# A change to a kernel

A Trainium2 kernel in Tile. Each change is traced through the code before it is run; then its result is given, and at the end why.

## The inputs

From the reference program:

~~~python
kernel_name = 'mk_gnn_resnorm_d1_gnn_r8_23a17b'
~~~

The reference program's inputs, by name, type and shape:

~~~text
x: float32 [12500, 160]
src: int32 [400000]
dst: int32 [400000]
edge_attr_4: float32 [400000, 4]
edge_attr_64: float32 [400000, 64]
node_vec1: float32 [12500, 1]
L0_gnn_lin1_ws: float32 [64, 64]
L0_gnn_lin1_wv: float32 [32, 32]
L0_gnn_fc_w1: float32 [64, 64]
L0_gnn_fc_w2: float32 [64, 224]
L0_gnn_sc_ws: float32 [64, 96]
L0_gnn_sc_wv: float32 [32, 32]
L0_gnn_lin2_ws: float32 [96, 96]
L0_gnn_lin2_wv: float32 [128, 32]
~~~

## The kernel

This version passes the check below.

~~~python
import math
from contextlib import ExitStack
import concourse.bass as bass
import concourse.tile as tile
from concourse import mybir
from concourse.bass import ds
from concourse.masks import make_identity
from concourse._compat import with_exitstack
F32 = mybir.dt.float32
I32 = mybir.dt.int32
I16 = mybir.dt.int16
BF16 = mybir.dt.bfloat16
AF = mybir.ActivationFunctionType
OP = mybir.AluOpType
AX = mybir.AxisListType
ENG = mybir.EngineType
PSUM = bass.MemoryType.PSUM
P = 128
S = 64
V = 32
V3 = 3 * V
D = S + V3
TB = 5
BG = 25
EG = BG * TB * P
BT = 3
EB = BT * P
W = 16
Q = 4
KB = 4
SIDE = KB * BT
CT = 2 * SIDE
AHEAD = 3 * CT
NF = 4
MARGIN = 128
NO = 16
NWT = 224
NPR = 2 * S + 3 * V3
ROWS = 4 * W
CYC = [(i, (i + 1) % 3, (i + 2) % 3) for i in range(3)]
PIECE = {k: n for n, k in enumerate(
    ("w2a", "w2b", "D0", "D1", "D2", "C0", "C1", "C2", "w1a", "w1b", "B0", "B1", "B2"))}
@with_exitstack
def gnn_kernel(
    ctx: ExitStack,
    tc: tile.TileContext,
    x,
    xs_t,
    xv_t,
    attr,
    src,
    dst,
    dst_b,
    ea,
    es_t,
    lin1_ws,
    lin1_wv,
    fc_w1,
    fc_w2,
    sc_ws,
    sc_wv,
    lin2_ws,
    lin2_wv,
    out,
):
    nc = tc.nc
    N = x.shape[0]
    NT = attr.shape[1]
    NP = NT * P
    G = src.shape[0]
    GT = src.shape[2]
    TT = G * GT
    NB = -(-TT // BT)
    RATE = round(N / NB)
    assert NP >= N - 1 + W
    consts = ctx.enter_context(tc.tile_pool(name="consts", bufs=1))
    dram = ctx.enter_context(tc.tile_pool(name="dram", bufs=1, space=bass.MemoryType.DRAM))
    h_tab = dram.tile([N, D], F32, name="h_tab")
    bounds = dram.tile([1, NB], I32, name="bounds")
    of_tile = dram.tile([1, NB * BT], I32, name="of_tile")
    least = dram.tile([1, 1], I32, name="least")
    in_order = ctx.enter_context(ExitStack())
    in_order.enter_context(tc.manual_schedule(
        engines={ENG.PE, ENG.DVE, ENG.Activation, ENG.Pool, ENG.SP}))
    rel = consts.tile([P, TT], I16, name="rel")
    rows = consts.tile([1, NB], I32, name="rows")
    early = consts.tile([1, 1], F32, name="early")
    zero = consts.tile([P, 1], F32, name="zero")
    nc.vector.memset(zero, 0.0)
    ones = consts.tile([1, P], F32, name="ones")
    nc.vector.memset(ones, 1.0)
    again = consts.tile([1, 1], I32, name="again")
    redo = consts.tile([1, 1], I32, name="redo")
    loads = ctx.enter_context(tc.tile_pool(name="loads", bufs=2))
    ends = ctx.enter_context(ExitStack())
    ends_pool = ends.enter_context(tc.tile_pool(name="ends", bufs=1))
    def quads(halves):
        out = []
        for t in range(0, max(halves), 2):
            out.append([(half, u) for u in range(t, t + 2) for half in range(2) if u < halves[half]])
        return out
    chunks = [(c, (SIDE, SIDE)) for c in range(0, TT - CT + 1, CT)]
    left = len(chunks) * CT
    if left < TT:
        assert BT <= TT - left < 2 * BT
        chunks.append((left, (BT, TT - left - BT)))
    def tile_of(c, half, u):
        t0, halves = chunks[c]
        return t0 + half * halves[0] + u
    steps = []
    for c, (_, halves) in enumerate(chunks):
        for i, slots in enumerate(quads(halves)):
            steps.append((c, i, [(tile_of(c, half, u), half, u) for half, u in slots]))
    slot_of = {}
    for _, _, tiles in steps:
        for t, _, _ in tiles:
            slot_of[t] = len(slot_of)
    aheads = {}
    def ahead(t):
        a0 = t // AHEAD * AHEAD
        if a0 not in aheads:
            n = min(AHEAD, TT - a0)
            idx = loads.tile([P, AHEAD], I32, name="idx")
            eat = loads.tile([P, AHEAD, 4], F32, name="eat")
            k = 0
            while k < n:
                g, u = divmod(a0 + k, GT)
                m = min(n - k, GT - u)
                nc.sync.dma_start(idx[:, k:k + m], src[g][:, u:u + m])
                nc.sync.dma_start(eat[:, k:k + m].rearrange("p t k -> p (t k)"),
                                  ea[g].rearrange("p t k -> p (t k)")[:, 4 * u:4 * (u + m)])
                k += m
            aheads[a0] = a0, idx, eat
        return aheads[a0]
    def index(t):
        a0, idx, _ = ahead(t)
        return idx[:, t - a0:t - a0 + 1]
    def by_slots(out, of, n, f):
        m = n // CT
        for u in range(SIDE if m else 0):
            o, i = out[:, 2 * u:2 * u + 1], of[:, u:u + 1]
            f(bass.AP(tensor=o.tensor, offset=o.offset,
                      ap=[o.ap[0], [CT * o.ap[1][0], m], [o.ap[1][0], 2], *o.ap[2:]]),
              bass.AP(tensor=i.tensor, offset=i.offset,
                      ap=[i.ap[0], [CT * i.ap[1][0], m], [SIDE * i.ap[1][0], 2], *i.ap[2:]]),
              u // BT, m)
        return m * CT
    def blocks_of(j):
        c, k = divmod(j, KB)
        n = -(-chunks[c][1][0] // BT)
        return 2 * KB * c + k, 2 * KB * c + n + k
    def in_pairs(a):
        return a.rearrange("o (c k h) -> o h c k", k=KB, h=2)
    def behind(ins, mark):
        if mark is not None:
            tc.add_manual_dep(ins.ins, mark.ins.name, mybir.DependencyInfo(
                mybir.DependencyClass.Sync, mybir.DependencyReason.DATA), reason="order")
    ess = {}
    def load_chunk(c, queue=nc.sync, mark=None):
        if c in ess:
            return
        t0, halves = chunks[c]
        es = ess[c] = loads.tile([2 * S, SIDE * P], F32, name="es")
        for half, n in enumerate(halves):
            to = es[half * S:(half + 1) * S]
            e0 = (t0 + half * halves[0]) * P
            ins = queue.dma_start(to[:, :n * P], es_t[:, e0:e0 + n * P])
            behind(ins, mark)
    ident = consts.tile([P, P], F32, name="ident")
    make_identity(nc, ident)
    iota_i = consts.tile([P, W], I32, name="iota_i")
    nc.gpsimd.iota(iota_i, pattern=[[1, W]], base=0, channel_multiplier=0)
    eps = consts.tile([P, 1], F32, name="eps")
    nc.vector.memset(eps, 1e-5)
    w1 = consts.tile([2 * S, 2 * S], F32, name="w1")
    nc.vector.memset(w1, 0.0)
    w2 = consts.tile([2 * S, 2, NWT], F32, name="w2")
    nc.vector.memset(w2, 0.0)
    l2 = consts.tile([P, 11, V3], F32, name="l2")
    nc.vector.memset(l2, 0.0)
    share = ends_pool.tile([1, NB], I32, name="share")
    even = NB // (2 * KB) * 2 * KB
    nc.gpsimd.iota(share[:, :even], pattern=[[2 * KB * RATE, even // (2 * KB)], [RATE, KB], [KB * RATE, 2]],
                   base=0, channel_multiplier=0)
    nc.gpsimd.iota(share[:, even:], pattern=[[RATE, NB - even]], base=even * RATE, channel_multiplier=0)
    U = 4
    dt = ends_pool.tile([P, TT], I32, name="dt")
    lo = ends_pool.tile([P, NB], F32, name="lo")
    CH = 4 * U * P
    starts = list(range(0, N, CH))
    with tc.tile_pool(name="nodes", bufs=len(starts)) as nodes, tc.tile_pool(
        name="nodes_ps", bufs=6, space=PSUM
    ) as nps, tc.tile_pool(name="z_ps", bufs=2, space=PSUM) as zps:
        loaded = []
        def load(c0):
            cn = min(CH, N - c0)
            quarters = 4 if cn == CH else 1
            assert quarters == 4 or cn <= U * P
            xa = nodes.tile([P, CH], F32, name="xa")
            nc.sync.dma_start(xa[:S, :cn], xs_t[:, c0:c0 + cn])
            nc.sync.dma_start(xa[S:, :cn], xv_t[:2 * V, c0:c0 + cn])
            xz = nodes.tile([P, U * P], F32, name="xz")
            cq = cn // quarters
            z = xv_t[2 * V:, c0:c0 + cq]
            if quarters == 4:
                nc.sync.dma_start(xz[:, :cq], bass.AP(tensor=z.tensor, offset=z.offset,
                                                      ap=[[z.ap[0][0], V], [cq, 4], [1, cq]]))
            else:
                nc.sync.dma_start(xz[S:S + V, :cq], z)
            loaded.append((c0, cn, quarters, cq, xa, xz))
        load(starts[0])
        at = consts.tile([P, NT], F32, name="at")
        nc.scalar.dma_start(at, attr)
        l1 = consts.tile([P, P], F32, name="l1")
        nc.vector.memset(l1, 0.0)
        nc.scalar.dma_start(l1[:S, :S], lin1_ws)
        for i in range(2):
            r = slice(S + i * V, S + (i + 1) * V)
            nc.scalar.dma_start(l1[r, r], lin1_wv)
        scales = [(l1[:S], 1.0 / math.sqrt(S)), (l1[S:], 1.0 / math.sqrt(V))]
        def scale():
            for m, by in scales:
                nc.vector.tensor_scalar_mul(m, m, by)
            scales.clear()
        def block_diagonal(name, w, n, scale, queue=nc.scalar):
            k = w.shape[0]
            m = consts.tile([n * k, n * k], F32, name=name)
            nc.vector.memset(m, 0.0)
            for i in range(n):
                queue.dma_start(m[i * k:(i + 1) * k, i * k:(i + 1) * k], w)
            if scale != 1.0:
                scales.append((m, scale))
            return m
        l1z = consts.tile([P, P], F32, name="l1z")
        nc.vector.memset(l1z, 0.0)
        for q in range(4):
            nc.scalar.dma_start(l1z[q:q + 4 * V - 3:4, q * V:(q + 1) * V], lin1_wv)
        scales.append((l1z, 1.0 / math.sqrt(V)))
        for m, by in scales:
            nc.scalar.mul(m, m, by)
        scales.clear()
        nc.scalar.dma_start(dt[0:1], dst[0:1])
        for c0 in starts[1:]:
            load(c0)
        index(0)
        raw = ends_pool.tile([2 * S, NWT], F32, name="raw")
        for half in range(2):
            r = slice(half * S, (half + 1) * S)
            nc.sync.dma_start(w1[r, r], fc_w1)
            nc.sync.dma_start(raw[r], fc_w2)
        def bases():
            firsts = dt[0:1, 0:(even - 1) * BT + 1:BT].rearrange("o (c h k) -> o h c k", k=KB, h=2)
            for half in range(2):
                nc.vector.tensor_copy(in_pairs(rows[:, :even])[:, half], firsts[:, half])
            nc.vector.tensor_copy(rows[:, even:], dt[0:1, even * BT:(NB - 1) * BT + 1:BT])
            base_f = ends_pool.tile([1, NB], F32, name="base_f")
            nc.vector.tensor_copy(base_f, rows)
            for b0 in range(0, NB, U * P):
                b1 = min(NB, b0 + U * P)
                ps = nps.tile([P, U, P], F32, name="hp").rearrange("p u c -> p (u c)")
                nc.tensor.matmul(ps[:, :b1 - b0], ones, base_f[:, b0:b1], start=True, stop=True)
                nc.scalar.copy(lo[:, b0:b1], ps[:, :b1 - b0])
            nc.vector.tensor_sub(share, rows, share)
            nc.vector.tensor_reduce(early, share, AX.X, OP.min)
            nc.vector.tensor_scalar(early, early, -float(MARGIN), None, op0=OP.is_lt)
        for c0, cn, quarters, cq, xa, xz in loaded:
            if c0 == 3 * CH:
                bases()
            ht = nodes.tile([P, 4 * U, D], F32, name="ht", bufs=3)
            nt = -(-cn // P)
            first = c0 // P
            full = cn // P
            for t0 in range(0, nt, U):
                ps = nps.tile([P, U, P], F32, name="hp")
                for t in range(t0, min(t0 + U, nt)):
                    n = min(P, cn - t * P)
                    nc.tensor.matmul(ps[:n, t - t0], xa[:, t * P:t * P + n], l1,
                                     start=True, stop=True)
                k = min(U, full - t0)
                nc.vector.tensor_mul(
                    ht[:, t0:t0 + k, :P], ps[:, :k],
                    at[:, first + t0:first + t0 + k, None].to_broadcast([P, k, P]))
                if t0 + k < nt <= t0 + U:
                    n = cn - full * P
                    nc.vector.tensor_scalar(ht[:n, full, :P], ps[:n, full - t0],
                                            at[:n, first + full:first + full + 1], None, op0=OP.mult)
            pz = zps.tile([P, U, 4, V], F32, name="pz")
            r = slice(0, P) if quarters == 4 else slice(S, S + V)
            by = l1z if quarters == 4 else l1[r, r]
            for u in range(-(-cq // P)):
                n = min(P, cq - u * P)
                nc.tensor.matmul(pz[:n, u, :quarters].rearrange("p q c -> p (q c)"),
                                 xz[r, u * P:u * P + n], by, start=True, stop=True)
            if quarters == 4:
                nc.vector.tensor_mul(
                    ht[:, :, P:].rearrange("p (q u) c -> p u q c", q=4), pz,
                    at[:, first:first + 4 * U].rearrange("p (q u) -> p u q", q=4)[:, :, :, None]
                    .to_broadcast([P, U, 4, V]))
            else:
                nc.vector.tensor_mul(ht[:, :full, P:], pz[:, :full, 0],
                                     at[:, first:first + full, None].to_broadcast([P, full, V]))
            if cn > full * P:
                n = cn - full * P
                nc.vector.tensor_scalar(ht[:n, full, P:], pz[:n, full, 0],
                                        at[:n, first + full:first + full + 1], None, op0=OP.mult)
            nc.gpsimd.dma_start(
                h_tab[c0:c0 + full * P, :].rearrange("(q p) d -> p q d", p=P), ht[:, :full])
            if cn > full * P:
                nc.sync.dma_start(h_tab[c0 + full * P:c0 + cn, :], ht[:n, full])
    load_chunk(0, nc.gpsimd)
    nc.gpsimd.dma_start(dt, dst)
    iota = consts.tile([P, W], F32, name="iota")
    nc.vector.tensor_copy(iota, iota_i)
    for half in range(2):
        r = slice(half * S, (half + 1) * S)
        at_c = 0
        for a, b in ((64, 128), (0, 64), (192, 224), (160, 192), (128, 160)):
            nc.vector.tensor_scalar_mul(w2[r, half, at_c:at_c + b - a], raw[r, a:b], 1.0 / math.sqrt(64))
            at_c += b - a
    scs = consts.tile([S, V3], F32, name="scs")
    nc.sync.dma_start(scs, sc_ws)
    scv = block_diagonal("scv", sc_wv, 3, 1.0 / math.sqrt(V), nc.sync)
    al_s = 0.25 / math.sqrt(96)
    al_v = 0.25 / math.sqrt(128)
    maps = [("s", 0, ("w1a", "w1b"), lin2_ws, 0, 0, al_s)]
    maps += [("v", 0, (f"B{i}",), lin2_wv, S, i * V, al_v) for i in range(3)]
    for i, j, l in CYC:
        maps += [("s", 1 + i, (f"C{i}",), lin2_ws, S, 0, al_s / math.sqrt(3)),
                 ("v", 1 + i, ("w2a", "w2b"), lin2_wv, 0, i * V, al_v),
                 ("v", 1 + i, (f"D{j}",), lin2_wv, S + V, l * V, -al_v / math.sqrt(2)),
                 ("v", 1 + i, (f"D{l}",), lin2_wv, S + V, j * V, al_v / math.sqrt(2))]
    terms = {}
    for to, part, pieces, w, r0, c0, by in maps:
        for k, piece in enumerate(pieces):
            four, at_p = divmod(PIECE[piece], 4)
            if four == 3:
                at_p = 3 - (len(PIECE) - 1) % 4 + at_p
            m = terms.setdefault((to, part, four), len(terms))
            at_r = at_p * V
            r = l2[at_r:at_r + V, m, c0:c0 + w.shape[1]]
            nc.sync.dma_start(r, w[r0 + k * V:r0 + (k + 1) * V])
            scales.append((r, by))
    assert len(terms) == 11
    scales.append((scs, 1.0 / math.sqrt(S)))
    def relative(out, of, b0, m):
        l = lo[:, 2 * b0:2 * b0 + 1]
        nc.vector.tensor_tensor(
            out, of, bass.AP(tensor=l.tensor, offset=l.offset,
                             ap=[l.ap[0], [2 * KB * l.ap[1][0], m], [l.ap[1][0], 2]]), op=OP.subtract)
    for t in range(by_slots(rel, dt, TT, relative), TT):
        nc.vector.tensor_tensor(rel[:, slot_of[t]:slot_of[t] + 1], dt[:, t:t + 1],
                                lo[:, t // BT:t // BT + 1], op=OP.subtract)
    scale()
    ends.close()
    in_order.close()
    sums = ctx.enter_context(tc.tile_pool(name="sums", bufs=1))
    acc = sums.tile([V3, 2, NP], F32, name="acc")
    ZP = 16
    assert NP % ZP == 0
    def clear(k):
        c = slice(k * (NP // ZP), (k + 1) * (NP // ZP))
        nc.scalar.copy(acc[:, :, c], zero[:V3, :, None].to_broadcast([V3, 2, NP // ZP]))
    class Banks:
        def __init__(self, pool, name, cols, bufs):
            self.tiles = [pool.tile([P, cols], F32, name=f"{name}{k}") for k in range(bufs)]
            self.next = 0
        def tile(self, shape, dtype, name, tag=None):
            t = self.tiles[self.next]
            self.next = (self.next + 1) % len(self.tiles)
            flat = t[:shape[0], :math.prod(shape[1:])]
            names = "abc"[:len(shape) - 1]
            return flat.rearrange(f"p ({' '.join(names)}) -> p {' '.join(names)}",
                                  **dict(zip(names[1:], shape[2:])))
    def hidden(pool, psum, es, halves, t0, n, later=None):
        ph = psum.tile([2 * S, Q * P], F32, name="ph", tag="misc")
        hid = pool.tile([2 * S, Q * P], F32, name="hid")
        ends = [max(0, min(n, m - t0)) for m in halves]
        assert ends[0] >= ends[1]
        for k, c0, c1 in ((2 * S, 0, ends[1]), (S, ends[1], ends[0])):
            if c1 > c0:
                c = slice(c0 * P, c1 * P)
                nc.tensor.matmul(ph[:k, c], w1[:k, :k], es[:k, t0 * P + c0 * P:t0 * P + c1 * P],
                                 start=True, stop=True)
                def activate(k=k, c=c):
                    return nc.scalar.activation(hid[:k, c], ph[:k, c], AF.Silu,
                                                scale=1.0 / math.sqrt(64))
                if later is None:
                    activate()
                else:
                    later.append(activate)
        return hid
    def gather(pool, idx):
        hg = pool.tile([P, Q, D], F32, name="hg")
        for t, i in enumerate(idx):
            nc.gpsimd.indirect_dma_start(
                out=hg[:, t, :], out_offset=None, in_=h_tab,
                in_offset=bass.IndirectOffsetOnAxis(ap=i, axis=0))
        return hg
    def weights(psum, hid, slots):
        pw = psum.tile([P, Q, 256], F32, name="pw")
        n = len(slots)
        for t in range(0, n, 2):
            half, c = slots[t]
            m = min(2, n - t)
            assert half == 0 and all(slots[t + k] == (k, c) for k in range(m))
            last = nc.tensor.matmul(pw[:, t:t + m, :NWT], hid[:m * S, c * P:(c + 1) * P],
                                    w2[:m * S, :m], start=True, stop=True)
        return pw, last
    def products(pool, pw, hg, n, between=None):
        pr = pool.tile([P, Q, NPR], F32, name="pr", bufs=3)
        full = pr[:, :n, PIECE["w2a"] * V:]
        two = bass.AP(tensor=full.tensor, offset=full.offset,
                      ap=[full.ap[0], full.ap[1], [(PIECE["w1a"] - PIECE["w2a"]) * V, 2], [1, S]])
        nc.vector.tensor_mul(
            two,
            pw[:, :n, :2 * S].rearrange("p t (k c) -> p t k c", k=2),
            hg[:, :n, None, :S].to_broadcast([P, n, 2, S]))
        if between:
            between.pop(0)()
        for k, first in enumerate(("D0", "C0", "B0")):
            first = PIECE[first] * V
            nc.vector.tensor_mul(
                pr[:, :n, first:first + V3].rearrange("p t (i c) -> p t i c", i=3),
                pw[:, :n, None, 2 * S + k * V:2 * S + (k + 1) * V].to_broadcast([P, n, 3, V]),
                hg[:, :n, S:].rearrange("p t (i c) -> p t i c", i=3))
            if between:
                between.pop(0)()
        return pr
    def select(pool, r, e):
        oh = pool.tile([P, W], F32, name="oh")
        nc.vector.tensor_tensor(oh, r.to_broadcast([P, W]), iota, op=OP.is_equal)
        sel = pool.tile([P, 1, 4, W], F32, name="sel1")
        nc.vector.tensor_mul(sel, oh[:, None, None, :].to_broadcast([P, 1, 4, W]),
                             e[:, None, :, None].to_broadcast([P, 1, 4, W]))
        return sel
    sorted_eat = {}
    def by_slot(t):
        a0, _, eat = ahead(t)
        if a0 not in sorted_eat:
            n = min(AHEAD, TT - a0)
            eas = loads.tile([P, AHEAD, 4], F32, name="eas")
            m = n // CT
            for u in range(0, SIDE if m else 0, 2):
                o, i = eas[:, 2 * u:2 * u + 1], eat[:, u:u + 1]
                nc.scalar.copy(
                    bass.AP(tensor=o.tensor, offset=o.offset,
                            ap=[o.ap[0], [4 * CT, m], [8, 2], [4, 2], [1, 4]]),
                    bass.AP(tensor=i.tensor, offset=i.offset,
                            ap=[i.ap[0], [4 * CT, m], [4, 2], [4 * SIDE, 2], [1, 4]]))
            m *= CT
            for k in range(m, n):
                o = slot_of[a0 + k] - a0
                nc.scalar.copy(eas[:, o], eat[:, k])
            sorted_eat[a0] = eas
        return sorted_eat[a0]
    def select_quad(pool, tiles):
        n = len(tiles)
        t0 = slot_of[tiles[0][0]]
        u = t0 % AHEAD
        oh = pool.tile([P, Q, W], F32, name="oh4")[:, :n]
        nc.vector.tensor_tensor(oh, rel[:, t0:t0 + n, None].to_broadcast([P, n, W]),
                                iota[:, None, :].to_broadcast([P, n, W]), op=OP.is_equal)
        sel = pool.tile([P, Q, 4, W], F32, name="sel", bufs=3)
        nc.vector.tensor_mul(
            sel[:, :n], oh[:, :, None, :].to_broadcast([P, n, 4, W]),
            by_slot(tiles[0][0])[:, u:u + n, :, None].to_broadcast([P, n, 4, W]))
        return sel
    def add_tile(pa, half, sel, t, pr, start, stop):
        return nc.tensor.matmul(pa[half * ROWS:(half + 1) * ROWS, :NPR],
                                sel[:, t].rearrange("p k w -> p (k w)"), pr, start=start, stop=stop)
    def turned(psum, sa, tt, b, n, later=None):
        pt = psum.tile([P, 512], F32, name="pt", tag="misc")
        k = n * ROWS
        for four in range(4):
            c = min(four * P, NPR - P)
            nc.tensor.transpose(pt[:, four * P:four * P + k], sa[:k, c:c + P], ident[:k, :k])
        by = pt.rearrange("c (f b k n) -> c f k b n", f=4, b=2, k=4)
        copies = [lambda: nc.scalar.copy(tt[:, :6, b:b + n].rearrange("c (f k) b n -> c f k b n", f=2),
                                         by[:, :2, 1:, :n]),
                  lambda: nc.scalar.copy(tt[:, 6:, b:b + n], by[:, 2:, 0, :n])]
        if later is None:
            for f in copies:
                f()
        else:
            later.extend(copies)
    def second(pool, psum, tt, nb):
        po = psum.tile([V3, 2, NO, W], F32, name="po", tag="misc")
        for k, to in enumerate("sv"):
            of = [key for key in terms if key[0] == to]
            for n, (_, part, four) in enumerate(of):
                assert part and four < 2 or not part and four >= 2
                r = slice(P - V if four == 3 else 0, P)
                a = tt[r, four * 3 + part - 1 if part else 4 + four]
                nc.tensor.matmul(po[:, k, :nb], l2[r, terms[to, part, four]], a[:, :nb],
                                 start=(n == 0), stop=(n == len(of) - 1))
        os = pool.tile([V3, 2, NO, W], F32, name="os", bufs=1)
        nc.scalar.copy(os[:, :, :nb], po[:, :, :nb])
        return os
    def add(base, os, b):
        window = acc[:, :, ds(base, W)]
        nc.vector.tensor_add(window, window, os[:, :, b])
    def finish(fin, psum, t0, nt, p, most=NF):
        whole = nt if p == P else nt - 1
        xt = fin.tile([P, most, D], F32, name="xt", bufs=2)
        held = []
        if whole < nt:
            nc.vector.memset(xt[:, whole], 0.0)
        parts = [(slice(t0 * P, (t0 + whole) * P), slice(0, whole), P)] if whole else []
        if whole < nt:
            parts.append((slice((t0 + whole) * P, (t0 + whole) * P + p), slice(whole, nt), p))
        for nodes_of, k, n in parts:
            nc.sync.dma_start(xt[:n, k], x[nodes_of, :].rearrange("(t p) d -> p t d", p=n))
        def turn(k):
            if not held:
                held.extend(fin.tile([P, most, *shape], F32, name=name) for name, shape in (
                    ("z", [2 * V3]), ("sg", [V3]), ("y", [D]), ("st", [6]), ("mv", [2]),
                    ("rs", [])))
            z = held[0]
            c = (t0 + k) * P
            pp = psum.tile([P, 2, V3], F32, name="pp", tag="misc")
            for m in range(2):
                nc.tensor.transpose(pp[:, m], acc[:, m, c:c + P], ident[:V3, :V3])
            return lambda: nc.vector.tensor_scalar(
                z[:, k], pp.rearrange("p m c -> p (m c)"), at[:, t0 + k:t0 + k + 1], None,
                op0=OP.mult)
        def gates():
            z, sg = held[:2]
            nc.scalar.activation(sg[:, :nt], z[:, :nt, :V3], AF.Sigmoid)
        def gated():
            z, sg, y = held[:3]
            nc.vector.tensor_mul(y[:, :nt, :S], z[:, :nt, :S], sg[:, :nt, :S])
            nc.vector.tensor_mul(
                y[:, :nt, S:].rearrange("p t (c i) -> p t i c", i=3),
                z[:, :nt, V3:].rearrange("p t (i c) -> p t i c", i=3),
                sg[:, :nt, None, S:].to_broadcast([P, nt, 3, V]))
        def residual():
            y = held[2]
            nc.vector.tensor_add(y[:, :nt], y[:, :nt], xt[:, :nt])
        def moments():
            _, _, y, st, mv, _ = held
            for k in range(nt):
                nc.vector.bn_stats(st[:, k], y[:, k])
            for k in range(nt):
                nc.vector.bn_aggr(mv[:, k], st[:, k])
        def root():
            mv, rs = held[4:]
            nc.scalar.activation(rs[:, :nt], mv[:, :nt, 1], AF.Sqrt, bias=eps)
        def norm():
            _, _, y, _, mv, rs = held
            nc.vector.reciprocal(rs[:, :nt], rs[:, :nt])
            for k in range(nt):
                nc.vector.tensor_scalar(y[:, k], y[:, k], mv[:, k, 0:1], rs[:, k:k + 1],
                                        op0=OP.subtract, op1=OP.mult)
            for nodes_of, k, n in parts:
                nc.sync.dma_start(out[nodes_of, :].rearrange("(t p) d -> p t d", p=n), y[:n, k])
        return [lambda k=k: turn(k) for k in range(nt)] + [
            gates, gated, residual, moments, root, norm]
    tiles_of_nodes = -(-N // P)
    LAST = NF
    jobs = [(t, min(NF, tiles_of_nodes - LAST - t), P)
            for t in range(0, tiles_of_nodes - LAST, NF)]
    last_job = (tiles_of_nodes - LAST, LAST, N - (tiles_of_nodes - 1) * P)
    with tc.tile_pool(
        name="fin", bufs=1
    ) as fin, tc.tile_pool(
        name="late", bufs=2
    ) as late, tc.tile_pool(name="edge", bufs=2) as edge, tc.tile_pool(
        name="deep", bufs=4
    ) as deep, tc.tile_pool(name="banks", bufs=1, space=PSUM) as banks:
        pw_ps = Banks(banks, "pw", Q * 256, 2)
        pa_ps = Banks(banks, "pa", 512, 2)
        misc_ps = Banks(banks, "misc", 512, 2)
        hids = {}
        def farthest(pool):
            far = pool.tile([P, 2], F32, name="far", bufs=1)
            def of(k, op):
                nc.vector.tensor_reduce(far[:, k:k + 1], rel, AX.X, op)
            def both():
                nc.vector.tensor_scalar(far[:, 0:1], far[:, 0:1], -float(W - 1), None, op0=OP.add)
                nc.vector.tensor_scalar(far[:, 1:2], far[:, 1:2], -1.0, None, op0=OP.mult)
                nc.vector.tensor_tensor(far[:, 0:1], far[:, 0:1], far[:, 1:2], op=OP.max)
                pf = misc_ps.tile([1, P], F32, name="pf", tag="misc")
                nc.tensor.transpose(pf, far[:, 0:1], ident)
                out = pool.tile([1, 1], F32, name="out_of", bufs=1)
                nc.vector.tensor_reduce(out, pf, AX.X, OP.max)
                nc.vector.tensor_scalar(again, out, 0.0, float(G), op0=OP.is_gt, op1=OP.mult)
                nc.vector.tensor_scalar(out, out, 0.0, None, op0=OP.is_gt)
                nc.vector.tensor_tensor(redo, early, out, op=OP.max)
            return {20: lambda: of(0, OP.max), 22: lambda: of(1, OP.min), 24: both}
        def fetch(n):
            if n < len(steps):
                c, i, tiles = steps[n]
                if i == 0:
                    load_chunk(c, mark=marks[0])
                for t, _, _ in tiles:
                    ahead(t)
        def hide(n):
            if n >= len(steps):
                return
            c, i, _ = steps[n]
            if i % 2:
                return
            load_chunk(c, mark=marks[0])
            hids[c, i // 2] = hidden(edge, misc_ps, ess[c], chunks[c][1], 2 * i, 4, later)
        CHN = 500
        def self_connection(c0):
            cn = min(CHN, N - c0)
            xs = loads.tile([S, CHN], F32, name="xs2", bufs=1)
            nc.sync.dma_start(xs[:, :cn], xs_t[:, c0:c0 + cn])
            xv = loads.tile([V3, CHN], F32, name="xv2", bufs=1)
            nc.sync.dma_start(xv[:, :cn], xv_t[:, c0:c0 + cn])
            def part(k, w, t):
                p = misc_ps.tile([V3, CHN], F32, name="psc", tag="misc")
                nc.tensor.matmul(p[:, :cn], w, t[:, :cn], start=True, stop=True)
                return lambda: nc.vector.tensor_add(acc[:, k, c0:c0 + cn], acc[:, k, c0:c0 + cn],
                                                    p[:, :cn])
            return [lambda: part(0, scs, xs), lambda: part(1, scv, xv)]
        later, closed = [], []
        marks = [None]
        def catch_up():
            fs = later + closed
            later.clear()
            closed.clear()
            for k, f in enumerate(fs):
                ins = f()
                if k == 0:
                    behind(ins, marks[0])
        pas = {}
        tts = {}
        turns = []
        maps_due, turns_due, adds = [], [], []
        def due(queue, n):
            out = []
            while queue and queue[0][0] <= n:
                out.append(queue.pop(0)[1:])
            return out
        def close(j, n):
            sa = late.tile([P, NPR], F32, name="sa")
            pa = pas.pop(j)
            closed.append(lambda: nc.scalar.copy(sa, pa[:, :NPR]))
            turns_due.append((n + 2, j, sa))
        def turn_blocks(n, j, sa):
            if not turns:
                tts[0] = late.tile([P, 8, NO, W], F32, name="tt", bufs=1)
            turned(misc_ps, sa, tts[0], len(turns), 2, later)
            turns.extend((2 * j, 2 * j + 1))
            if len(turns) == NO or NB - 2 * j - 2 in (28, 18, 8, 2, 0):
                done = list(turns)
                turns.clear()
                maps_due.append((n + 1, done))
        def output(n, blocks):
            while adds:
                for a in add_up(adds[0][0]):
                    add(*a)
            os = second(late, misc_ps, tts[0], len(blocks))
            at_base = {}
            run = sorted(blocks)
            while run:
                m = 1
                while m < len(run) and run[m] == run[0] + m:
                    m += 1
                _, values = nc.values_load_multi_w_load_instructions(
                    rows[0:1, run[0]:run[0] + m], engines=[ENG.DVE], min_val=0, max_val=N - 1,
                    skip_runtime_bounds_check_because="every entry of dst is the index of a node")
                at_base.update(zip(run[:m], values))
                run = run[m:]
            adds.extend((n + 2, b, os, k, at_base[b]) for k, b in enumerate(blocks))
        assert NB % 2 == 0
        ended = set()
        def sum_up(n, tiles, pr, sel):
            for slot, (t, half, u) in sorted(enumerate(tiles), key=lambda k: (k[1][2], k[1][1])):
                k, m = divmod(u, BT)
                j = t // CT * KB + k
                b = blocks_of(j)[half]
                assert b == t // BT
                if j not in pas and m == 0:
                    pas[j] = pa_ps.tile([P, 512], F32, name="pa")
                stop = m == BT - 1 or t == TT - 1
                add_tile(pas[j], half, sel, slot, pr[:, slot], start=(m == 0), stop=stop)
                if stop:
                    ended.add(b)
                    if set(blocks_of(j)) <= ended:
                        close(j, n)
        def add_up(n):
            if not adds or adds[0][0] > n:
                return []
            _, b, os, k, base = adds.pop(0)
            waiting.discard(blocks_of(b // 2)[b % 2])
            return [(base, os, k)]
        waiting = set(range(NB))
        to_do = list(jobs)
        turning, doing = [], []
        def begin():
            if to_do and not turning and not doing:
                t, nt, p = to_do[0]
                end = (t + nt - 1) * P + p
                if not waiting or min(waiting) * RATE >= end + MARGIN:
                    job = finish(fin, misc_ps, *to_do.pop(0))
                    turning.extend(job[:nt])
                    doing.extend(job[nt:])
        with tc.manual_schedule(engines={ENG.PE, ENG.DVE, ENG.Activation, ENG.Pool}):
            fetch(0)
            hide(0)
            catch_up()
            hide(2)
            waits = []
            pieces = list(range(0, N, CHN))
            products_due = []
            checks = farthest(late)
            for n, (c, i, tiles) in enumerate(steps):
                if 2 <= n < 2 + ZP // 2:
                    for k in range(2):
                        clear(2 * (n - 2) + k)
                fetch(n + 4)
                hg = gather(deep, [index(t) for t, _, _ in tiles])
                pw, marks[0] = weights(pw_ps, hids[c, i // 2], [(half, u - i // 2 * 4) for _, half, u in tiles])
                catch_up()
                if n in checks:
                    checks[n]()
                free = n % 2 == 0 or n + 3 >= len(steps)
                step_on = doing.pop(0) if doing and not turning else None
                ready = []
                pr = products(edge, pw, hg, len(tiles), [lambda n=n: ready.extend(add_up(n))] * 2)
                sel = select_quad(edge, tiles)
                for a in ready:
                    add(*a)
                if step_on:
                    step_on()
                begin()
                waits.append((tiles, pr, sel))
                if len(waits) > 2:
                    sum_up(n, *waits.pop(0))
                if free and turning:
                    turning.pop(0)()()
                elif free and products_due:
                    products_due.pop(0)()()
                for blocks, in due(maps_due, n):
                    output(n, blocks)
                for j, sa in due(turns_due, n):
                    turn_blocks(n, j, sa)
                hide(n + 3)
                if n % 30 == 13 and pieces:
                    products_due.extend(self_connection(pieces.pop(0)))
            catch_up()
            assert not pieces and not products_due
            last_steps = finish(fin, misc_ps, *last_job, most=LAST)
            n = len(steps)
            while waits:
                sum_up(n, *waits.pop(0))
                marks[0] = None
                catch_up()
            while turns_due or maps_due:
                n += 1
                for blocks, in due(maps_due, n):
                    output(n, blocks)
                for j, sa in due(turns_due, n):
                    turn_blocks(n, j, sa)
                catch_up()
            assert len(adds) <= NO
            n += 2
            while adds:
                for a in add_up(n) + add_up(n):
                    add(*a)
            while turning or doing or to_do:
                begin()
                for f in turning:
                    f()()
                for f in doing:
                    f()
                turning.clear()
                doing.clear()
            for f in last_steps[:LAST]:
                f()()
            for f in last_steps[LAST:]:
                f()
        n_redo = nc.values_load(redo[0:1, 0:1], min_val=0, max_val=1)
        with tc.For_i(0, n_redo, 1):
            n_again = nc.values_load(again[0:1, 0:1], min_val=0, max_val=G)
            for half in range(2):
                nc.sync.dma_start(
                    bounds[:, :even].rearrange("o (c h k) -> o h c k", k=KB, h=2)[:, half],
                    in_pairs(rows[:, :even])[:, half])
            nc.sync.dma_start(bounds[:, even:], rows[:, even:])
            for t in range(BT):
                nc.sync.dma_start(of_tile[0].rearrange("(b t) -> b t", t=BT)[:, t:t + 1],
                                  bounds[0, :, None])
            with tc.For_i(0, n_again, 1) as g, tc.For_i(0, GT, 1) as k:
                t = g * GT + k
                idx = loads.tile([P, 1], I32, name="idx1", bufs=1)
                nc.sync.dma_start(idx, src[ds(g, 1), :, ds(k, 1)].rearrange("o p t -> p (o t)"))
                eat = loads.tile([P, 4], F32, name="eat1", bufs=1)
                nc.sync.dma_start(eat, ea[ds(g, 1), :, ds(k, 1)].rearrange("o p t k -> p (o t k)"))
                base0 = loads.tile([P, 1], I32, name="base1", bufs=1)
                nc.sync.dma_start(base0, of_tile[0:1, ds(t, 1)].to_broadcast([P, 1]))
                to = loads.tile([P, 1], I32, name="to1", bufs=1)
                nc.sync.dma_start(to, dst[:, ds(t, 1)])
                line = loads.tile([1, P], I32, name="line1", bufs=1)
                with nc.allow_non_contiguous_dma(reason="one tile's destinations"):
                    nc.sync.dma_start(line, dst[:, ds(t, 1)].rearrange("p o -> o p"))
                ends = loads.tile([1, 2], I32, name="ends1", bufs=1)
                for k, op in enumerate((OP.min, OP.max)):
                    nc.vector.tensor_reduce(ends[:, k:k + 1], line, AX.X, op)
                nc.sync.dma_start(least, ends[:, 0:1])
                low = loads.tile([P, 1], I32, name="low1", bufs=1)
                nc.sync.dma_start(low, least.to_broadcast([P, 1]))
                es = loads.tile([2 * S, SIDE * P], F32, name="es")
                nc.sync.dma_start(es[:S, :P], es_t[:, ds(t * P, P)])
                hid = hidden(edge, misc_ps, es, (1, 0), 0, 1)
                hg = gather(deep, [idx])
                pr = products(edge, weights(pw_ps, hid, [(0, 0)])[0], hg, 1)
                r = edge.tile([P, 1], F32, name="r", bufs=1)
                had = edge.tile([P, 2], F32, name="had", bufs=1)
                nc.vector.tensor_tensor(r, to, base0, op=OP.subtract)
                nc.vector.tensor_scalar(had[:, 0:1], r, 0.0, None, op0=OP.is_ge)
                nc.vector.tensor_scalar(had[:, 1:2], r, float(W), float(2 * NP), op0=OP.is_lt,
                                        op1=OP.mult)
                nc.vector.tensor_mul(had[:, 0:1], had[:, 0:1], had[:, 1:2])
                nc.vector.tensor_tensor(r, to, low, op=OP.subtract)
                nc.vector.tensor_add(r, r, had[:, 0:1])
                first = nc.values_load(ends[0:1, 0:1], min_val=0, max_val=N - 1)
                last = nc.values_load(ends[0:1, 1:2], min_val=0, max_val=N - 1)
                with tc.For_i(first, last + 1, W) as base:
                    base = nc.s_assert_within(
                        base, 0, N - 1, skip_runtime_bounds_check_because="it is at most `last`")
                    pa = pa_ps.tile([P, 512], F32, name="pa")
                    sel = select(late, r, eat)
                    add_tile(pa, 0, sel, 0, pr[:, 0], start=True, stop=True)
                    sa = late.tile([P, NPR], F32, name="sa")
                    nc.scalar.copy(sa[:ROWS], pa[:ROWS, :NPR])
                    tt = late.tile([P, 8, NO, W], F32, name="tt", bufs=1)
                    turned(misc_ps, sa, tt, 0, 1)
                    add(base, second(late, misc_ps, tt, 1), 0)
                    nc.vector.tensor_scalar_add(r, r, -float(W))
            for pool, job, most in [(fin, job, NF) for job in jobs] + [(fin, last_job, LAST)]:
                job_steps = finish(pool, misc_ps, *job, most=most)
                for f in job_steps[:job[1]]:
                    f()()
                for f in job_steps[job[1]:]:
                    f()
_WEIGHTS = ["lin1_ws", "lin1_wv", "fc_w1", "fc_w2", "sc_ws", "sc_wv", "lin2_ws", "lin2_wv"]
def kernel(**inputs):
    import numpy as _np
    import concourse.bacc as _bacc
    import concourse.tile as _tile
    from concourse import mybir as _mybir
    from concourse.bass_utils import run_bass_kernel_spmd as _run
    def given(name):
        return _np.asarray(inputs[name])
    x, src, dst = given("x"), given("src"), given("dst")
    n, e = x.shape[0], src.shape[0]
    nt = -(-(n - 1 + W) // P)
    attr = _np.zeros(nt * P, x.dtype)
    attr[:n] = given("node_vec1")[:, 0]
    tiles = BG * TB
    laid = {
        "x": x,
        "xs_t": x[:, :S].T,
        "xv_t": x[:, S:].reshape(n, V, 3).transpose(2, 1, 0).reshape(V3, n),
        "attr": attr.reshape(nt, P).T,
        "src": src.reshape(-1, tiles, P).transpose(0, 2, 1),
        "dst": dst.reshape(-1, P).T,
        "dst_b": dst.reshape(-1, EG),
        "ea": given("edge_attr_4").reshape(-1, tiles, P, 4).transpose(0, 2, 1, 3),
        "es_t": given("edge_attr_64").T,
        **{k: given(f"L0_gnn_{k}") for k in _WEIGHTS},
    }
    nc = _bacc.Bacc("TRN2", target_bir_lowering=False, num_devices=1)
    arrays, args = {}, []
    for name, a in laid.items():
        a = _np.ascontiguousarray(a)
        arrays[f"in_{name}_dram"] = a
        args.append(nc.dram_tensor(f"in_{name}_dram", a.shape, _mybir.dt.from_np(a.dtype),
                                   kind="ExternalInput").ap())
    args.append(nc.dram_tensor("out_0_dram", x.shape, F32, kind="ExternalOutput").ap())
    with _tile.TileContext(nc) as tc:
        gnn_kernel(tc, *args)
    r = _run(nc, [arrays], core_ids=[0])
    return r.results[0]["out_0_dram"]
~~~

## The check

Each version is built for the chip and then run in the instruction-level simulator with its race detector on. The run must end, and the outputs must be finite and agree with the reference within bounds. A version can fail by a data race, a semaphore race, a deadlock, NaN or inf, wrong values, a read of memory that it has not written, or a refusal by the build. The simulator fills memory that was never written with NaN and refuses most reads of bytes that still belong to an earlier tile. Tile gives a tile its slot at its first write; tiles of one tag take their slots in the order in which the code first writes them, while other ready work may be reordered; a deadlock over slots is found when the kernel is built.

## Change 1, to the kernel above

~~~diff
--- before.py
+++ after.py
@@ -398,13 +398,10 @@
         return hg
     def weights(psum, hid, slots):
         pw = psum.tile([P, Q, 256], F32, name="pw")
-        n = len(slots)
-        for t in range(0, n, 2):
-            half, c = slots[t]
-            m = min(2, n - t)
-            assert half == 0 and all(slots[t + k] == (k, c) for k in range(m))
-            last = nc.tensor.matmul(pw[:, t:t + m, :NWT], hid[:m * S, c * P:(c + 1) * P],
-                                    w2[:m * S, :m], start=True, stop=True)
+        for t, (half, c) in enumerate(slots):
+            r = slice(half * S, (half + 1) * S)
+            last = nc.tensor.matmul(pw[:, t, :NWT], hid[r, c * P:(c + 1) * P], w2[r, half],
+                                    start=True, stop=True)
         return pw, last
     def products(pool, pw, hg, n, between=None):
         pr = pool.tile([P, Q, NPR], F32, name="pr", bufs=3)
~~~

### Trace

1. The diff has one hunk, in `weights`.
 - Removed: the loop over pairs, its assert, and one matmul per pair with `hid[:m * S, ...]` as stationary operand, `w2[:m * S, :m]` as moving operand and `pw[:, t:t + m, :NWT]` as output.
 - Added: one matmul per slot, on `r = slice(half * S, (half + 1) * S)`, with `hid[r, ...]`, `w2[r, half]` and `pw[:, t, :NWT]`.
 - Touched: the PSUM tiles `pw0` and `pw1`, and reads of `hid` and `w2`. No pool, tag or explicit semaphore changes; `last` is still returned for `marks[0]`.

2. Values. `w2` is zeroed, then `w2[r, half, at_c:at_c + b - a]` is filled for both halves, with widths 64+64+32+32+32 = 224. So `w2[0:64, 0]` and `w2[64:128, 1]` hold the weights, and the off-diagonal blocks are zero. The old pair gave slot 0 the product of rows 0-63 and slot 1 the product of rows 64-127, plus zeros. The new matmuls compute the same two products. The arithmetic agrees.

3. Slots. `quads` yields for a full step (0,u), (1,u), (0,u+1), (1,u+1). The caller passes `(half, u - i // 2 * 4)`, so step 0 has c = 0,0,1,1 and step 1 has c = 2,2,3,3. `hid` is [128, 512]; c = 3 reads columns 384 to 511. Is every read row written? `hidden` activates all 128 rows for columns below `ends[1]` and 64 rows up to `ends[0]`. A slot with half 1 exists only for `u < halves[1]`, so its upper rows were written. The redo path passes `[(0, 0)]`, rows 0-63 only. No unwritten read appears.

4. Operand legality. Both operands start at partition 0 or at 64, and both match in K = 64. The output is 128 partitions by 224 fp32, or 896 bytes. Slot t starts at byte 1024·t, so it ends at 896, 1920, 2944 or 3968: no matmul crosses a 2 KiB bank. These shapes are legal.

5. Accumulation bits. Slots 0 and 1 share a bank, and slot 1's `start=True` clears bits over that whole bank. Does that harm slot 0? The bits are cleared but the data is not, and each group is a single matmul with start and stop. Nothing accumulates later, so this closes.

6. Placement in the array. A matmul on partitions 0-63 uses the first two 32-row groups, and one on 64-127 uses the last two. The Trainium skill's TensorE page takes the row position from the start partition of the operands and states that matmuls in distinct row groups run concurrently. For a full step the stream is now:
 - t=0: rows 0-63, bank 0, all four quadrants;
 - t=1: rows 64-127, bank 0, all four quadrants;
 - t=2: rows 0-63, bank 1;
 - t=3: rows 64-127, bank 1.
 The columns are disjoint (0-223 and 256-479), but bank and quadrants are identical.

7. Does anything order t=0's writes before t=1's? Both are TensorE instructions under `manual_schedule`, and no wait is placed between them. `behind` touches only a later chunk load and the first deferred function. Queue order is the only order, and start and end order does not keep two streams from writing in the same cycles. The PSUM page of the Trainium skill says that different row tiles cannot access one bank at the same time, that software must separate them, and that two such writes, of one tiling mode, into one bank × quadrant raise `PSUM_COLLISION` at four or more columns. Here there are 224 columns each. Automatic dependencies give two TensorE instructions only queue order, which does not suffice across row tiles of one tiling mode that write one bank × quadrant.

8. Did the removed form meet this? With m = 2 it read `hid[:128]`, all row groups, one matmul per bank. With m = 1 it used rows 0-63 alone, and a neighbour of K = 128 shares those rows. In `hidden`, K = 128 and K = 64 both start at row 0, so they overlap in rows. In `second`, `slice(P - V, P)` alternates with full-height operands that also cover its rows. No disjoint row tiles meet in one bank there, so the conflict is new.

9. Readers. `products` reads `pw` on VectorE after all writes of the tile through tracked dependencies, and the next use of the same `pw` tile waits for those reads. `last` is still the last matmul on the queue. Nothing else changes.

10. Weighing. Values, coverage and bounds hold. The one fault is the unordered pair of row tiles on one bank, first met at t=0 and t=1 of step 0 and repeated in every step with two halves. The forecast is a PSUM bank conflict; the remaining doubt is whether the simulator's detector models overlapping row tiles of fp32 matmuls.

Verdict before the run: it fails with a data race (chance of passing: 27 in 100).

### Result

The version failed with a data race.

~~~text
PsumBankConflict: PSUM bank conflict (core 0): PE WRITE(pw0_499) and the earlier PE WRITE(pw0_499) both use PSUM bank 0, partitions 0-31, and nothing orders them: the earlier instruction is PE instruction #130 and engine PE is only synchronized with PE instructions through #128. PSUM collision: two Tensor Engine matmuls from different row tiles (stationary operands at SBUF partitions 0 and 64, tiling mode 64x128) write the same PSUM bank quadrant (partitions 0-127 and 0-127) without ordering. The PE array runs different row tiles of one tiling mode concurrently; on trn2 this is NRT error 1004 (PSUM_COLLISION) at 4 or more fp32 columns per matmul and silently wrong sums at 1-2 columns.
Prior Instruction I-526 :  PE Matmult wait:S[Activation_49]>=7 out=[dt.float32@pw0_499_set:[[1024, 128], [1, 224]]] in=[dt.float32@w2_92_set:[[448, 64], [1, 224]], dt.float32@hid_507_set:[[512, 64], [1, 128]]] start_tensor_calc=True stop_tensor_calc=True tile_size=(64, 128) tile_position=(0, 0) 
Current Instruction I-527 :  PE Matmult wait:S[DVE_49]>=60 out=[dt.float32@pw0_499_set+256:[[1024, 128], [1, 224]]] in=[dt.float32@w2_92_set+28896:[[448, 64], [1, 224]], dt.float32@hid_507_set+32768:[[512, 64], [1, 128]]] start_tensor_calc=True stop_tensor_calc=True tile_size=(64, 128) tile_position=(64, 0) 
~~~

## Trying a fix

Steps 6 and 7 found this: instructions I-526 and I-527 are t=0 and t=1, row positions 0 and 64, both in bank 0 of `pw0`. A repair must give each half its own bank; half-major slot order does so, provided `rel` and `eas` follow it.

~~~diff
--- before.py
+++ after.py
@@ -98,5 +98,5 @@
         out = []
         for t in range(0, max(halves), 2):
-            out.append([(half, u) for u in range(t, t + 2) for half in range(2) if u < halves[half]])
+            out.append([(half, u) for half in range(2) for u in range(t, t + 2) if u < halves[half]])
         return out
     chunks = [(c, (SIDE, SIDE)) for c in range(0, TT - CT + 1, CT)]
@@ -139,7 +139,8 @@
         m = n // CT
         for u in range(SIDE if m else 0):
-            o, i = out[:, 2 * u:2 * u + 1], of[:, u:u + 1]
+            s = 2 * u - u % 2
+            o, i = out[:, s:s + 1], of[:, u:u + 1]
             f(bass.AP(tensor=o.tensor, offset=o.offset,
-                      ap=[o.ap[0], [CT * o.ap[1][0], m], [o.ap[1][0], 2], *o.ap[2:]]),
+                      ap=[o.ap[0], [CT * o.ap[1][0], m], [2 * o.ap[1][0], 2], *o.ap[2:]]),
               bass.AP(tensor=i.tensor, offset=i.offset,
                       ap=[i.ap[0], [CT * i.ap[1][0], m], [SIDE * i.ap[1][0], 2], *i.ap[2:]]),
@@ -444,5 +445,5 @@
                             ap=[o.ap[0], [4 * CT, m], [8, 2], [4, 2], [1, 4]]),
                     bass.AP(tensor=i.tensor, offset=i.offset,
-                            ap=[i.ap[0], [4 * CT, m], [4, 2], [4 * SIDE, 2], [1, 4]]))
+                            ap=[i.ap[0], [4 * CT, m], [4 * SIDE, 2], [4, 2], [1, 4]]))
             m *= CT
             for k in range(m, n):
~~~

Full steps now put half 0 in slots 0 and 1 (one bank) and half 1 in slots 2 and 3 (the next). The short chunk has three tiles in half 0 and at most two in half 1, so it keeps the split. The new risk is a layout mismatch giving wrong values: `rel` uses slots 2u - u % 2 and two later, `eas` the same order, the rest `slot_of`. Tile counts and space are unchanged, so a pass is expected. Chance of passing: 88 in 100.

The patched version passed the check.

The run confirms that giving each half its own bank removes the conflict and that the outputs with the reordered `rel` and `eas` agree with the reference within bounds; the patched version was not run on a chip. The patch cures the fault and keeps one matmul per slot, giving up only the slot-by-slot alternation of the two halves in the stream. "must give each half its own bank" is too strong: a real wait between the two matmuls would also order them.

## Why change 1 failed

The deciding rule, on the Trainium skill's PSUM page, is that different row tiles may not access one bank at the same time and that software must order them. Before the change, one matmul over both halves wrote both slots of a pair, the zero blocks of `w2` keeping the halves apart. A chip is harmed too: the page measured error 1004 at such widths (this kernel on a chip: not run).

The trace in hindsight. Steps 6 and 7 decided it, and they hold. The result settles the doubt left in step 10: the detector does model row tiles of fp32 matmuls.

To carry over. When a matmul over stacked halves is split into one matmul per half, compare the start partitions of the operands with the PSUM banks of the outputs: disjoint row tiles of one tiling mode writing one bank × quadrant need more than TensorE queue order.
